# A change to a kernel

A Trainium2 kernel in raw Bass. Each change is traced through the code before it is run; then its result is given, and at the end why.

## The inputs

From the reference program:

~~~python
kernel_name = 'mk_conv_preact_d2_conv_nchw128_r4_fb5ca2'
~~~

The reference program's inputs, by name, type and shape:

~~~text
x: float32 [2, 32, 64, 64]
L0_conv_offset_w: float32 [8, 32, 3, 3]
L0_conv_offset_b: float32 [8]
L0_conv_weight_w: float32 [4, 32, 3, 3]
L0_conv_weight_b: float32 [4]
L0_conv_proj_w: float32 [32, 32, 1, 1]
L0_conv_bn_gamma: float32 [32]
L0_conv_bn_beta: float32 [32]
L1_conv_w_p: float32 [18, 32, 3, 3]
L1_conv_b_p: float32 [18]
L1_conv_w_m: float32 [9, 32, 3, 3]
L1_conv_b_m: float32 [9]
L1_conv_w_conv: float32 [32, 32, 3, 3]
~~~

## The kernel

This version passes the check below. Parts that the changes do not touch are left out, as marked.

~~~python
from contextlib import ExitStack
from itertools import zip_longest
import concourse.bass as bass
from concourse import mybir
ALU = mybir.AluOpType
ACT = mybir.ActivationFunctionType
F32 = mybir.dt.float32
I32 = mybir.dt.int32
U32 = mybir.dt.uint32
AX_X = mybir.AxisListType.X
P = 128
B, C, H, W = 2, 32, 64, 64
HW = H * W
CORNERS = P // C
WP = W + 2
FLAT = (H + 2) * WP
TT = 4
GPIX = TT * P
GROWS = GPIX // W
GB = HW // GPIX
NG = B * GB
Q = 4
QROWS = H // Q
QPIX = QROWS * W
RAWN = QPIX + W + 8
QFLAT = QROWS * WP
PT0 = QPIX // P
PT = 9
FULL = QFLAT // PT
REST = QFLAT % PT
BELOW = (QFLAT + WP - 1) // PT - FULL
# ... lines 32 to 34 left out
XQ = 1224
# ... lines 36 to 38 left out
ROW_OF = (W, WP)
# ... lines 40 to 42 left out
MARGIN = 2 * P
HALVES = [range(a, a + PT0 // 2) for a in (0, PT0 // 2)]
GT = 4
# ... lines 46 to 52 left out
XROWS = H + WROWS
XTOP = REACH1 - 1
HALF = (WROWS + 1) // 2
KEPT = 2 * CORNERS
HEAD = 10
# ... lines 58 to 66 left out
WGROUPS = [bg for unit in UNITS for bg in unit]
NW = TT * len(WGROUPS)
UT = 2 * TT
WLONG = (SIDE + GROWS - 2) * C
# ... lines 71 to 81 stand in the diff
             bias0=1, inner=1)
LATER = dict(fold_proj=P, conv_w1=4 * 32, grid1=27, grid2=27, w4=9 * C, steps1=WROWS, spread=SPREADS * P, wd0=C, wd=C,
             gamma=1, beta=1, bias1=1)
def parts(tile, widths):
    at, views = 0, {}
    for name, n in widths.items():
        views[name] = tile[:, at:at + n]
        at += n
    return views
def build(nc, x, early, later, columns, out):
    with ExitStack() as ctx:
# ... lines 93 to 96 left out
        def sem(name):
            return ctx.enter_context(nc.semaphore(name))
# ... lines 99 to 103 left out
        xq = sb("xq", [P, B, XQ])
        xn = sb("xn", [P, B, FLAT])
# ... lines 106 to 110 left out
        bias = [first_of["bias0"], later_of["bias1"]]
# ... lines 112 to 128 left out
        power = sb("power", [P, 1])
        aff = sb("aff", [P, 3, 2])
        edge = sb("edge", [P, 2])
        trow = sb("trow", [P, Q, PT, P])
        corners = trow[:].rearrange("p q t w -> p (q t w)")[:, 0:Q * PT0 * P].rearrange("p (q t w) -> p q t w", q=Q, t=PT0)
# ... lines 134 to 168 left out
        prow = [flat.rearrange("p (q t c) -> p q t c", q=Q, t=PT0)
                for flat in (sb("prow", [P, Q * PT0 * C])[:], v_flat[:, 1616:1616 + Q * PT0 * C])]
# ... lines 171 to 182 left out
        chat = [flat[:, at:at + SPREADS * GPIX].rearrange("p (k n) -> p k n", k=SPREADS)
                for flat, at in ((shared, BLOCKS1 * GPIX), (columns_of, B * XROWS * C))]
# ... lines 185 to 187 left out
        zero = sb("zero", [P, MARGIN // P * C])
# ... lines 189 to 208 left out
        xn_in = [[sem(f"xn_in{b}{q}") for q in range(Q)] for b in range(B)]
# ... lines 210 to 214 left out
        pads_zero = sem("pads_zero")
        ends_zero = sem("ends_zero")
        margin_out = sem("margin_out")
        dve_step = sem("dve_step")
        slot_taken = sem("slot_taken")
        variance = sem("variance")
# ... lines 221 to 226 stand in the diff
        edge_in = sem("edge_in")
        columns_mm = sem("columns_mm")
        tab_mm = sem("tab_mm")
        tab_copied = sem("tab_copied")
# ... lines 231 to 237 left out
        index = sem("index")
# ... lines 239 to 273 left out
        again = {k: sem(f"again_{k}") for k in (
            "ready", "tab_mm", "tab_copied", "tab_out", "conv_raw", "conv_sb", "conv_mm", "conv_read", "logit",
            "gate", "index", "used", "turned", "ysumT_copied", "y_mm", "step", "taken", "turning")}
        again_arrived = [sem(f"again_arrived{t}") for t in range(TT)]
        anew = {k: sem(f"anew_{k}") for k in (
            "ready", "conv_raw", "conv_sb", "conv_mm", "conv_read", "logit", "gate", "index", "used", "trans",
# ... lines 280 to 282 left out
        AT = {item: m for m, item in enumerate(ITEMS)}
        CONVS = {}
        for kind, i in ITEMS:
            done = sum(len(c) for c in CONVS.values())
            CONVS[kind, i] = [(done + k, bg) for k, bg in enumerate([GATHERED[i]] if kind == "G" else UNITS[i])]
# ... lines 288 to 301 left out
        def small_in(m):
            i, t = m // TT + 2, m % TT
            gather = [("G", i, k) for k in GATHER_OPS[t]] if i < NGA else []
            window = []
            for v, at in WEIGHT_STEPS.items():
                if m in at:
                    j, n = at.index(m), len(at)
# ... lines 309 to 312 left out
        def logits_in(m):
            return [(kind, i) for kind, i, k in small_in(m) if (kind, k) in (("G", 3), ("W", 2))]
# ... lines 315 to 325 left out
        def is_off(eng):
            eng.wait_ge(off_known, 1)
            return eng.value_load(off1_flag[0:1, 0:1])
        def head_view(b, g):
# ... lines 330 to 341 stand in the diff
        SENDS = len(SENT) + 3
        SENDS1 = PT + 3
        AFFINE = {(0, 0): 1, (0, 1): 2, "bn": 3, (1, 0): 4, (1, 1): 5}
        HEADS = {"act": (2, 3), "dve": (0, 1)}
        def column_rows(k):
            v = xcol[0][:, (XTOP + 1) * C:(XTOP + 1 + H) * C].rearrange("p (q r c) -> p r q c", q=Q, c=C)
# ... lines 348 to 351 left out
        def last_rows(tab):
            at = ((Q - 1) * QFLAT + FULL * PT) * P
            return [(bass.AP(tab.tensor, FULL * PT * P, [[PT * P, 1], [QFLAT * P, Q], [1, REST * P]]),
                     trow[FULL:FULL + 1, :, 0:REST, :].rearrange("p q t w -> p q (t w)")),
                    (bass.AP(tab.tensor, at + REST * P, [[PT * P, 1], [1, (PT - REST) * P]]),
                     trow[FULL:FULL + 1, Q - 1, REST:PT, :].rearrange("p t w -> p (t w)")),
                    (bass.AP(tab.tensor, at + PT * P, [[PT * P, BELOW], [1, PT * P]]),
                     trow[FULL + 1:FULL + 1 + BELOW, Q - 1, :, :].rearrange("p t w -> p (t w)"))]
        @block.sync
        def _(sp):
            def load_x(b):
                for q in range(Q):
                    n = QPIX + (W if q < Q - 1 else 0)
                    sp.dma_start(raw[C * q:C * (q + 1), b, 0:n],
                                 x[b].rearrange("c h w -> c (h w)")[:, q * QPIX:q * QPIX + n]).then_inc(x_in[b], 16)
            def load_shifted(b, q, skip=0):
                for g in range(CORNERS):
                    dy, dx = g // 2, g % 2
                    first = dx if q == 0 else 0
                    n = (QROWS - skip) * WP - first
                    src, dst = (1 + skip) * WP + first, (1 - dy + QROWS * q + skip) * WP + first - dx
                    sp.dma_start(xn[C * g:C * (g + 1), b, dst:dst + n],
                                 xq[C * q:C * (q + 1), b, src:src + n]).then_inc(xn_in[b][q], 16)
            def send_rows(tab, ts, done):
                n = len(ts) * P
                sp.dma_start(bass.AP(tab.tensor, ts.start * P, [[PT * P, FULL], [QFLAT * P, Q], [1, n]]),
                             trow[0:FULL, :, ts.start:ts.stop, :].rearrange("p q t w -> p q (t w)")).then_inc(done, 16)
            def send_last_rows(tab, done):
                for ap, rows in last_rows(tab):
                    sp.dma_start(ap, rows).then_inc(done, 16)
            def load_columns(b):
                sp.wait_ge(tab_out[f"1{b}"], 16 * (SENDS1 if b else SENDS))
                sp.wait_ge(xcol_clear, b + 1)
                for h in range(2):
                    src = bass.AP(table[1][b].tensor, (WP + 1) * P, [[P, W], [WP * P, H], [1, C]])
                    dst = xcol[b][W * h:W * (h + 1), (XTOP + 1) * C:(XTOP + 1 + H) * C]
                    sp.dma_start(dst.rearrange("p (r c) -> p r c", c=C), src).then_inc(xcol_in[b], 16)
            def send_corners(b, half, copied, done):
                sp.wait_ge(copied, half.stop)
                sp.dma_start(bass.AP(table[0][b].tensor, half.start * P,
                                     [[PT0 * P, P], [QPIX * P, Q], [1, len(half) * P]]),
                             corners[:, :, half.start:half.stop, :].rearrange("p q t w -> p q (t w)")).then_inc(done, 16)
            def send_pixels(b):
                if b == 0:
                    sp.wait_ge(pixels_in, 1)
                else:
                    sp.wait_ge(tab_copied, NT)
                sp.dma_start(bass.AP(positions[b].tensor, MARGIN * C, [[PT0 * C, P], [QPIX * C, Q], [1, PT0 * C]]),
                             prow[b].rearrange("p q t c -> p q (t c)")).then_inc(tab_out[f"positions{b}"], 16)
            def load_window(n):
                b, g = WGROUPS[n]
                if n >= NWIN:
                    sp.wait_ge(win_used, TT * (n + 1 - NWIN))
                for h in range(2):
                    first = MARGIN - REACH * W + g * GROWS + h - REACH
                    src = bass.AP(positions[b].tensor, first * C, [[W * C, W], [W * C, SIDE], [1, WLONG]])
                    sp.dma_start(window[n % NWIN][W * h:W * (h + 1)], src).then_inc(win_in[n % NWIN], 16)
            for b in range(B):
                load_x(b)
            sp.wait_ge(pads_zero, PADS["zero"])
            for b in range(B):
# ... lines 413 to 435 stand in the diff
            for n in range(NWIN, len(WGROUPS)):
                if WGROUPS[n][0] and not WGROUPS[n - 1][0]:
                    sp.wait_ge(tab_out["positions1"], 16)
                load_window(n)
# ... lines 440 to 446 stand in the diff
                send_rows(table[1][0], ts, tab_out["10"])
# ... lines 448 to 454 stand in the diff
                sp.wait_ge(out_copied, b * GB + i + 1)
                for t in range(TT):
                    sp.dma_start(out[b].rearrange("c h w -> c (h w)")[:, bass.ds(i * GPIX + t * P, P)],
                                 fin[C * t:C * (t + 1), u, :]).then_inc(stored[u], 16)
            for g, rows in ROWS_IN.items():
                for c in rows:
                    sp.wait_ge(tab_copied, NT + PT + c + 1)
# ... lines 462 to 467 left out
            for b in range(B):
                with sp.Fori(0 if b else 3, GB // 2) as i:
                    for u in range(2):
                        store(b, 2 * i + u, u)
            for u in range(2):
                sp.wait_ge(stored[u], 16 * TT * NG // 2)
            with sp.If(is_off(sp)):
                for b in range(B):
                    with sp.Fori(0, GB) as i:
                        sp.wait_ge(anew["out_copied"], b * GB + i + 1)
                        sp.dma_start(out[b].rearrange("c h w -> c (h w)")[:, bass.ds(i * GPIX, GPIX)],
                                     fin_anew).then_inc(anew["stored"], 16)
                sp.wait_ge(anew["stored"], 16 * NG)
        @block.gpsimd
        def _(pool):
            def invert(n, col):
                pool.wait_ge(variance, n)
                nc.gpsimd.tensor_tensor(aff[:, col, 0:1], mv[:, col, 1:2], power[:], ALU.pow).then_inc(inverse, 1)
            def gather(tab, S, slot, t, done, into=got):
                for s in range(S):
                    k = t * S + s
                    pool.indirect_dma_start(into[t][:, s * P:(s + 1) * P], None, tab,
                                            bass.IndirectOffsetOnAxis(ap=idx[:, slot, k:k + 1], axis=0),
# ... lines 491 to 500 stand in the diff
            nc.gpsimd.tensor_copy(prow[0], corners[:, :, :, 0:C]).then_inc(pixels_in, 1)
            invert(2, 1)
            pool.wait_ge(tab_out["00"], 16 * len(HALVES))
            def fetch(g, u):
                pool.wait_ge(index, g + 1)
# ... lines 506 to 511 left out
            with pool.If(is_far(pool)):
                pool.wait_ge(again["tab_out"], 16 * len(HALVES))
                for n, (b, g) in enumerate(AGAIN):
                    pool.wait_ge(again["index"], n + 1)
# ... lines 516 to 521 left out
            def fetch1(b, g, u):
                pool.wait_ge(index, NGA + g + 1)
# ... lines 524 to 534 left out
            with pool.If(is_off(pool)):
                for b in range(B):
                    with pool.Fori(0, GB) as i:
                        pool.wait_ge(anew["index"], b * GB + i + 1)
# ... lines 539 to 543 left out
        def _(act):
            act.dma_start(early_sb[:], early).then_inc(early_in, 16)
            def head(l, b):
                act.wait_ge(affine, AFFINE[l, b])
# ... lines 548 to 553 stand in the diff
                for c in chunks:
                    act.wait_ge(made, n0 + c + 1)
                    nc.scalar.activation(trow[:, :, c, :].rearrange("p q (g c) -> p g q c", g=CORNERS),
                                         banks[(n0 + c) % len(banks)].rearrange("p (g q c) -> p g q c", g=CORNERS, q=Q),
                                         ACT.Copy).then_inc(copied, 1)
            def copy_corners(chunks, made, copied):
                for c in chunks:
                    act.wait_ge(made, c + 1)
                    nc.scalar.activation(corners[:, :, c, :].rearrange("p q (g c) -> p g q c", g=CORNERS),
                                         table_bank[c % len(table_bank)].rearrange("p (g q c) -> p g q c", g=CORNERS, q=Q),
                                         ACT.Copy).then_inc(copied, 1)
            def copy_conv(l, n, k, made, copied, n_turned=None, n_spread=None, N=None, bank=ps_raw):
# ... lines 566 to 571 left out
                nc.scalar.activation(conv_out[k][0:N, :], bank[0:N, :], ACT.Identity,
                                     bias=bias[l][0:N, 0:1]).then_inc(copied, 1)
# ... lines 574 to 579 left out
            def copy_conv0(n):
                copy_conv(0, n, n % 2, conv_raw, conv_sb, AT[CONV_OF[n - 2][0]] + 1 if n >= 2 else None)
            def exps0(item):
                kind, i = item
                if kind == "G":
                    exps(i % 2, AT[item], logit, gate)
                else:
                    act.wait_ge(logit, AT[item] + 1)
                    n = 4 * TT * len(UNITS[i])
                    nc.scalar.activation(wshift[:, i % 2, 1, 0:n], wshift[:, i % 2, 0, 0:n], ACT.Exp).then_inc(gate, 1)
# ... lines 590 to 594 left out
            def copy_pixels1(h):
                act.wait_ge(tab_mm, NC0 + h + 1)
                nc.scalar.activation(prow[1][:, :, HALVES[h].start:HALVES[h].stop, :].rearrange("p q t c -> p t q c"),
                                     pixel_bank.rearrange("p (t q c) -> p t q c", q=Q, c=C),
                                     ACT.Copy).then_inc(tab_copied, 1)
            act.wait_ge(used, TT)
# ... lines 601 to 621 stand in the diff
                    copy_sums0(*kj)
                if m < len(HALVES):
                    copy_pixels1(m)
                for n in CONV_AT.get((m, 1), []):
                    copy_conv0(n)
            with act.If(is_far(act)):
                act.wait_ge(again["ready"], 1)
                copy_corners(range(PT0), again["tab_mm"], again["tab_copied"])
# ... lines 630 to 633 left out
            act.wait_ge(affine, AFFINE["bn"])
# ... lines 635 to 640 left out
            for j in range(2 * B):
                nc.scalar.activation(yq[:, j, :], y_bank[j], ACT.Gelu, bias=aff[:, 2, 1:2],
                                     scale=aff[:, 2, 0:1]).then_inc(gelu, 1)
# ... lines 644 to 649 left out
            copy_rows(CHUNKS[:EARLY_ROWS], NT, tab_mm, tab_copied, (tab_out["00"], 16 * len(HALVES)))
            copy_conv(1, NG, 0, conv_raw, conv_sb, NI)
            copy_rows(CHUNKS[EARLY_ROWS:], NT, tab_mm, tab_copied)
            act.wait_ge(tab_copied, NT + PT)
# ... lines 654 to 668 left out
            def column_weights(g, u, k):
# ... lines 670 to 673 left out
                nc.scalar.activation(chat[u][:, k, 0:N], chat[u][:, k, 0:N], ACT.Relu, bias=1.0,
                                     scale=-1.0).then_inc(chat_in, 1)
# ... lines 676 to 736 left out
        def _(pe):
# ... lines 738 to 746 left out
            def make_columns(k):
                pe.wait_ge(tab_copied, NT + PT)
# ... lines 749 to 754 left out
            def make_corners(b, chunks, copied, made):
                for c in chunks:
                    if c >= len(table_bank):
                        pe.wait_ge(copied, c + 1 - len(table_bank))
                    for g in range(CORNERS):
                        a = g // 2 * W + g % 2 + c
                        last = nc.tensor.transpose(table_bank[c % len(table_bank)][:, g * P:(g + 1) * P],
                                                   raw[:, b, a:a + PT0 * (P - 1) + 1:PT0], idn[:])
                    last.then_inc(made, 1)
            def make_pixels1(h):
                pe.wait_ge(tab_copied, NC0 + h)
                for k, t in enumerate(HALVES[h]):
                    last = nc.tensor.transpose(pixel_bank[:, k * P:(k + 1) * P],
                                               raw[:, 1, t:t + PT0 * (P - 1) + 1:PT0], idn[:])
                last.then_inc(tab_mm, 1)
# ... lines 770 to 780 left out
            def convolve(l, b, r, made, bank=ps_raw):
                N = 3 * S_OF[l]
                v = xn[:, b, :].rearrange("p (r c) -> p r c", c=WP)
# ... lines 784 to 788 left out
            def convolve_apart(l, b, r, made):
                v = xn[:, b, :].rearrange("p (r c) -> p r c", c=WP)
                for k in range(4):
                    ty, tx = 2 * (k // 2), 2 * (k % 2)
                    m, at = min(32, CONV1 - 32 * k), 32 * k
                    last = nc.tensor.matmul(ps_raw[at:at + m, :], wconv[l][:, k, 0:m],
# ... lines 795 to 806 left out
                last.then_inc(made, 1)
            def start_conv(l, n, b, g, spreads=0):
                if b == 0 and g == 0:
                    pe.wait_ge(head_dve, len(HEADS["dve"]) * (l + 1))
# ... lines 811 to 817 stand in the diff
                    pe.wait_ge(chat_abs, SPREADS * spreads)
                convolve_apart(l, b, g * GROWS, conv_raw)
            def end_conv1(g):
                pe.wait_ge(conv_sb, NG + g + 1)
                pe.wait_ge(conv_read, NI + g)
                turn_parts(g % 2, conv_mm)
            def turn_item(item):
# ... lines 825 to 827 left out
                for j, (n, _) in enumerate(CONVS[item]):
# ... lines 829 to 840 left out
            def sum_windows(n):
# ... lines 842 to 845 left out
                for q, a in enumerate(cuts):
# ... lines 847 to 857 left out
            def start_y(b, j):
# ... lines 859 to 861 left out
                if j == 2:
                    pe.wait_ge(tab_copied, NT)
                elif j == 3:
                    pe.wait_ge(conv_sb, NG)
                nc.tensor.matmul(y_bank[j], fold[0:C, :], aff[0:C, b, 1:2].broadcast_to([C, GPIX]), start=True, stop=False)
# ... lines 867 to 917 left out
            with pe.If(flag):
                pe.wait_ge(again["ready"], 1)
                make_corners(1, range(PT0), again["tab_copied"], again["tab_mm"])
                pe.wait_ge(again["tab_copied"], PT0)
# ... lines 922 to 950 left out
            def interpolate(tile, pair):
# ... lines 952 to 961 left out
                for r in range(2):
                    for h in range(2):
                        at, tap, slot = (t + h, 8, t // 2) if pair == 2 else (t, GT + 2 * pair + h, t)
                        top = (g % GB) * GROWS + 2 * at + tap // 3 - 1 + r
# ... lines 966 to 969 left out
            def turn_samples(tile):
# ... lines 971 to 978 left out
                for a in range(0, KEPT, CORNERS):
                    last = nc.tensor.matmul(bank[:, 2 * P:3 * P],
                                            vlast[:, t % 2, a:a + CORNERS, :].rearrange("p w c -> p (w c)"), idn[:],
                                            start=(a == 0),
                                            stop=(a + CORNERS == KEPT), is_transpose=True)
                last.then_inc(v_turned, 1)
                pe.wait_ge(used, NGA * TT + tile + TT + 1)
                for q in range(CORNERS):
                    last = nc.tensor.matmul(bank[:, 0:P], prod[:, t % 2, q * P:(q + 1) * P], idn[:], start=(q == 0),
                                            stop=(q == CORNERS - 1), is_transpose=True)
                last.then_inc(trans, 1)
            def convolve_samples(g, bank, steps_of, tiles):
                pe.wait_ge(trans_copied, TT * g + tiles.stop)
                b = g // GB
                for s in steps_of:
                    for t in tiles:
# ... lines 995 to 999 left out
                        else:
                            q, at = g % GB // 2, g % 2 * GPIX
                            w, m = idn[:, C * q:C * (q + 1)], raw[:, b, at + a:at + z]
# ... lines 1003 to 1005 left out
                    last.then_inc(out_mm, 1)
            pe.wait_ge(columns_in, 32)
            combine(3, 0, 2 * B, later_stats)
# ... lines 1009 to 1015 stand in the diff
            turn_edge(1)
            combine(5, 2, 4, later_stats)
            make_rows(0, CHUNKS[4:EARLY_ROWS], NT, tab_copied, tab_mm)
            start_conv(1, NG, 0, 0)
            make_rows(0, CHUNKS[EARLY_ROWS:], NT, tab_copied, tab_mm)
# ... lines 1021 to 1028 left out
            pe.wait_ge(tab_copied, NT + PT)
# ... lines 1030 to 1035 left out
            for g in range(NG):
# ... lines 1037 to 1040 left out
                        convolve_samples(g - 1, ps_o, range(a, z), range(0, TT))
                conv = (1, NG + g + 3, (g + 3) // GB, (g + 3) % GB, g + 2) if g + 3 < NG else None
                rows = ROWS_IN.get(g, [])
                for t in range(TT):
# ... lines 1045 to 1051 stand in the diff
                    for pair in after[:1]:
                        interpolate(tile + 1, pair)
                    if t == 0 and g + 1 < NG:
                        if g + 2 < NG:
                            pe.wait_ge(conv_sb, NG + g + 3)
                        if rows:
                            pe.wait_ge(tab_copied, NT + PT + rows[0] + 1)
# ... lines 1059 to 1063 left out
                    elif t == 2:
                        fill(2, 4)
                        if rows[1:]:
                            pe.wait_ge(chat_abs, SPREADS * (g + 2))
                            make_rows(1, rows[1:], NT + PT, tab_copied, tab_mm, [ps_raw])
# ... lines 1069 to 1072 left out
                    elif t == 2 and conv:
                        if rows[1:]:
                            pe.wait_ge(tab_copied, NT + PT + rows[1] + 1)
# ... lines 1076 to 1092 left out
            def turn_anew(b, q, h):
                g = h + (b * GB + 2 * q)
                pe.wait_ge(anew["ready"], g + 1)
                convolve(1, b, h * GROWS + q * QROWS, anew["conv_raw"])
# ... lines 1097 to 1121 left out
        def _(dve):
            at = {"step": 0}
            lap = [0]
            chain = [dve_step]
            def mark(ins):
                ins.then_inc(chain[0], 1)
                at["step"] += 1
                return lap[0] + at["step"]
            def link(ins):
                dve.wait_ge(chain[0], mark(ins))
            def loop(start, end, steps_each, body):
                first = at["step"]
                with dve.Fori(start, end) as i:
                    lap[0] = (i - start) * steps_each
                    body(i)
                    assert at["step"] == first + steps_each, at["step"] - first
                lap[0] = 0
                at["step"] = first + (end - start) * steps_each
            def aggregate(n, col, bank, chunks):
                dve.wait_ge(stats_mm, n)
                link(nc.vector.bn_aggr(mv[:, col, :], bank[:, 0:6 * chunks].rearrange("p (k n) -> p k n", n=6)))
                nc.vector.tensor_scalar(mv[:, col, 1:2], mv[:, col, 1:2], BN_EPS if col == 2 else GN_EPS,
                                        None, ALU.add).then_inc(variance, 1)
            def finish_affine(n, col):
                scale, shift = aff[:, col, 0:1], aff[:, col, 1:2]
                dve.wait_ge(inverse, n)
                if col == 2:
                    link(nc.vector.tensor_tensor(scale, scale, gam[:], ALU.mult))
                ins = nc.vector.scalar_tensor_tensor(out=shift, in0=mv[:, col, 0:1], scalar=-1.0, in1=scale,
                                                     op0=ALU.mult, op1=ALU.mult)
                if col == 2:
                    link(ins)
                    ins = nc.vector.tensor_tensor(shift, bet[:], shift, ALU.add)
                ins.then_inc(affine, 1)
            def normalise(l, b):
                dve.wait_ge(affine, AFFINE[l, b])
                dve.wait_ge(pads_zero, PADS["xq"])
                nc.vector.tensor_scalar(inside(b), pixels(b), aff[:, b, 0:1], aff[:, b, 1:2],
# ... lines 1160 to 1169 stand in the diff
                nc.vector.tensor_scalar(xq[:, b, 1:1 + W], later_stats[:, GPIX // 2:GPIX // 2 + W], edge[:, 0:1],
                                        edge[:, 1:2], ALU.mult, ALU.add).then_inc(edge_in, 1)
            usual = dict(conv_mm=conv_mm, conv_read=conv_read, logit=logit, gate=gate, index=index)
            def coordinates(l, g, slot, n, on, taps=None):
# ... lines 1174 to 1181 left out
                nc.vector.tensor_tensor(co, ps_conv[l][:, 0:TT, 0:3 * D],
                                        grid[2 if taps else l][:].unsqueeze(1).broadcast_to([P, TT, 3 * D]),
                                        ALU.add).then_inc(on["conv_read"], 1)
                dve.wait_ge(on["conv_read"], n + 1)
                part = co[:, :, D:D + S] if l == 0 else co[:, :, 0:S]
                ins = nc.vector.tensor_tensor(part, part,
                                              rowpos[:, bass.ds(g * TT, TT)].unsqueeze(2).broadcast_to([P, TT, S]),
                                              ALU.add)
# ... lines 1190 to 1202 left out
            def indices(l, slot, n, on, taps=None):
# ... lines 1204 to 1208 left out
                link(nc.vector.tensor_scalar(rowidx[:, 0:N], fl[:, 0:N], float(ROW_OF[l]), None, ALU.mult))
                nc.vector.tensor_tensor(idx[:, slot, 0:N], rowidx[:, 0:N], fl[:, N:2 * N],
                                        ALU.add).then_inc(on["index"], 1)
            def softmax(slot, n, on):
                dve.wait_ge(on["gate"], n + 1)
                m = mod[:, slot, 0:4 * TT].rearrange("p (t s) -> p t s", s=4)
                link(nc.vector.tensor_reduce(soft[:, 1, :], m, AX_X, ALU.add))
                link(nc.vector.reciprocal(soft[:, 2, :], soft[:, 1, :]))
                link(nc.vector.tensor_tensor(modn[:, 0:4 * TT].rearrange("p (t s) -> p t s", s=4), m,
                                             soft[:, 2, :].unsqueeze(2).broadcast_to([P, TT, 4]), ALU.mult))
# ... lines 1219 to 1254 left out
            def next_places(g, u, k, made):
# ... lines 1256 to 1267 left out
                elif k == 1:
                    nc.vector.tensor_tensor(co, ps_conv[1][:, :, 0:3 * D],
                                            grid[1][:].unsqueeze(1).broadcast_to([P, TT, 3 * D]),
                                            ALU.add).then_inc(conv_read, 1)
                elif k == 2:
                    dve.wait_ge(conv_read, n + 1)
                    part = co[:, :, 0:GT]
                    nc.vector.tensor_tensor(part, part,
                                            rowpos[:, bass.ds(g * TT, TT)].unsqueeze(2).broadcast_to([P, TT, GT]),
                                            ALU.add).then_inc(logit, 1)
# ... lines 1278 to 1307 left out
                elif k == 11:
                    dve.wait_ge(index, NGA + g)
# ... lines 1310 to 1327 left out
                elif k == 15:
                    dve.wait_ge(chain[0], made["row"])
                    nc.vector.tensor_tensor(idx[:, u, 0:N], rowidx[:, 0:N], fl[:, N:2 * N],
                                            ALU.add).then_inc(index, 1)
# ... lines 1332 to 1338 left out
            def weigh_rows(g, t, u, first, between=lambda k: None):
                tile = g * TT + t
                for pair in pairs_of(t):
# ... lines 1342 to 1353 left out
                    nc.vector.tensor_tensor(
# ... lines 1355 to 1357 left out
                        hats_of.unsqueeze(3).broadcast_to([P, 2, WROWS, C]), ALU.mult).then_inc(v_read, 1)
# ... lines 1359 to 1361 left out
                nc.vector.tensor_tensor(vprod[:, t % 2, 0:half, :], vprod[:, t % 2, 0:half, :],
                                        vprod[:, t % 2, HALF:WROWS, :], ALU.add).then_inc(v_added, 1)
                if t % 2 == 0:
                    nc.vector.tensor_tensor(vlast[:, :, 0:WROWS - KEPT, :], vlast[:, :, 0:WROWS - KEPT, :],
                                            vlast[:, :, KEPT:WROWS, :], ALU.add).then_inc(v_added, 1)
            def next_gather_places(i, k, made):
# ... lines 1368 to 1374 left out
                if k == 0:
                    dve.wait_ge(conv_mm, n + 1)
                    nc.vector.tensor_tensor(co, ps_conv[0][:, 0:TT, :], grid[0][:].unsqueeze(1).broadcast_to([P, TT, 12]),
                                            ALU.add).then_inc(conv_read, 1)
# ... lines 1379 to 1408 left out
                elif k == 9:
                    dve.wait_ge(index, i)
# ... lines 1411 to 1433 left out
                elif k == 15:
                    dve.wait_ge(chain[0], made["row"])
                    nc.vector.tensor_tensor(idx[:, u, 0:N], rowidx[:, 0:N], fl[:, N:2 * N],
                                            ALU.add).then_inc(index, 1)
# ... lines 1438 to 1444 left out
            def next_window_weights(v, k, made):
# ... lines 1446 to 1471 left out
                elif k == 3:
                    dve.wait_ge(logit, n + 1)
                    dve.wait_ge(chain[0], made["low"])
                    nc.vector.scalar_tensor_tensor(out=at_unit, in0=around, scalar=-float(HI_OF[0]), in1=at_unit,
                                                   op0=ALU.add, op1=ALU.max).then_inc(conv_read, 1)
# ... lines 1477 to 1507 left out
                elif k == 12:
                    dve.wait_ge(chain[0], made["hat"])
                    made["hats"] = mark(nc.vector.tensor_tensor(
                        square, side[:, 0:N, :].unsqueeze(3).broadcast_to([P, N, SIDE, SIDE]),
                        side[:, N:2 * N, :].unsqueeze(2).broadcast_to([P, N, SIDE, SIDE]), ALU.mult))
                elif k == 13:
                    dve.wait_ge(chain[0], made["hats"])
                    made["hats"] = mark(nc.vector.tensor_tensor(taps[:, :, 0:2, :], taps[:, :, 0:2, :],
                                                                taps[:, :, 2:4, :], ALU.add))
                elif k == 14:
# ... lines 1518 to 1520 left out
                    made["wwgt"] = mark(nc.vector.tensor_tensor(wwgt[:, v % 2, 0:T, :], taps[:, :, 0, :],
                                                                taps[:, :, 1, :], ALU.add))
            def weigh_window(n):
# ... lines 1524 to 1528 left out
                nc.vector.tensor_tensor(
                    wprod[t % 2].rearrange("p (y x c) -> p y x c", y=SIDE, c=C),
                    window[n // TT % NWIN][:, :, 2 * t * C:(2 * t + SIDE) * C].rearrange("p y (x c) -> p y x c", c=C),
                    wwgt[:, v % 2, at_tile, :].rearrange("p (y x) -> p y x", y=SIDE).unsqueeze(3).broadcast_to(
                        [P, SIDE, SIDE, C]), ALU.mult).then_inc(win_used, 1)
            def weigh(S, t, slot, come, n_come, done, came=got_all, into=prod):
                dve.wait_ge(come, n_come)
                nc.vector.tensor_tensor(
# ... lines 1537 to 1539 left out
                    ALU.mult).then_inc(done, 1)
            def weigh_corners(g, t, u):
                dve.wait_ge(arrived[1][t], 16 * GT * (g + 1))
                nc.vector.tensor_tensor(
                    prod[:, t % 2, :].rearrange("p (k s c) -> p s k c", k=CORNERS, c=C),
                    got[t].rearrange("p (s k c) -> p s k c", s=GT, c=C),
                    wgt[:, u, 4 * GT * t:4 * GT * (t + 1)].rearrange("p (s k) -> p s k", s=GT).unsqueeze(3).broadcast_to(
                        [P, GT, CORNERS, C]), ALU.mult).then_inc(used, 1)
# ... lines 1548 to 1550 left out
            def scale_fold(b):
                dve.wait_ge(affine, AFFINE[0, b])
                nc.vector.tensor_scalar(fold_of[b][:], fold[:, 0:C], aff[:, b, 0:1], None, ALU.mult).then_inc(fold_scaled, 1)
# ... lines 1554 to 1559 left out
                last.then_inc(stats_in, 1)
            nc.vector.memset(far[:], 0.0).then_inc(used, TT)
            nc.vector.memset(raw[:, :, QPIX + W:RAWN], 0.0).then_inc(ends_zero, 1)
            nc.vector.memset(raw[C * (Q - 1):P, :, QPIX:QPIX + W], 0.0).then_inc(ends_zero, 1)
# ... lines 1564 to 1578 stand in the diff
            coordinates(0, GATHERED[1][1], 1, AT["G", 1], usual)
            indices(0, 1, AT["G", 1], usual)
            corner_weights(0, 1, AT["G", 1], usual)
            dve.wait_ge(chain[0], first["wwgt"])
# ... lines 1583 to 1588 left out
            for m in range(STEPS):
# ... lines 1590 to 1594 left out
                def between(place):
                    for kind, i, k in ops[place * len(ops) // gaps:(place + 1) * len(ops) // gaps]:
                        if kind == "G":
# ... lines 1598 to 1600 left out
                for place, n in enumerate(windows):
# ... lines 1602 to 1625 left out
            with dve.If(flag):
                main = at["step"]
                chain[0], at["step"] = again["step"], 0
# ... lines 1629 to 1647 left out
            def add_layer0(b):
                for h in range(2):
# ... lines 1650 to 1652 left out
                    nc.vector.tensor_tensor(view, view, yq[:, j, :], ALU.add).then_inc(added, 1)
# ... lines 1654 to 1812 left out
~~~

## The check

Each version is built for the chip and then run in the instruction-level simulator with its race detector on. The run must end, and the outputs must be finite and agree with the reference within bounds. A version can fail by a data race, a semaphore race, a deadlock, NaN or inf, wrong values, a read of memory that it has not written, or a refusal by the build. The simulator fills memory that was never written with NaN and refuses most reads of bytes that still belong to an earlier tile.

## Change 1, to the kernel above

~~~diff
--- before.py
+++ after.py
@@ -71,11 +71,11 @@
 ITEMS = [("G", 0), ("W", 0), ("G", 1), ("W", 1), ("G", 2), ("W", 2), ("G", 3), ("W", 3), ("W", 4), ("W", 5)]
 NI = len(ITEMS)
 EARLY_CONVS = 6
-TURN_AT = {(0, 1): [("G", 2)], (1, 1): [("W", 2)], (4, 1): [("G", 3)], (5, 1): [("W", 3)], (7, 1): [("W", 4)],
+TURN_AT = {(0, 1): [("G", 2)], (2, 0): [("W", 2)], (4, 1): [("G", 3)], (5, 1): [("W", 3)], (7, 1): [("W", 4)],
            (9, 1): [("W", 5)]}
-CONV_AT = {(0, 0): [6], (0, 1): [7], (1, 0): [8], (2, 0): [9], (2, 1): [10], (5, 0): [11], (6, 0): [12], (6, 1): [13],
+CONV_AT = {(0, 0): [6], (1, 0): [7], (1, 1): [8], (2, 1): [9], (3, 0): [10], (5, 0): [11], (6, 0): [12], (6, 1): [13],
            (8, 0): [14], (8, 1): [15]}
-WEIGHT_STEPS = {1: (0, 1), 2: (2, 3, 4), 3: (6, 7), 4: (8, 9), 5: (10, 11, 12)}
+WEIGHT_STEPS = {1: (0, 1), 2: (3, 4), 3: (6, 7), 4: (8, 9), 5: (10, 11, 12)}
 FOLD_AT = 1
 FAR_AT = 13
 EARLY = dict(ident=2 * P, conv_w0=4 * 32, conv_fold=27, grid0=12, rows=NG * TT, rooms=len(UNITS) * 2 * UT, steps=SIDE,
@@ -221,6 +221,8 @@
         inverse = sem("inverse")
         affine = sem("affine")
         norm_xq = sem("norm_xq")
+        shift_act = sem("shift_act")
+        shift_dve = sem("shift_dve")
         head_act = sem("head_act")
         head_dve = sem("head_dve")
         edge_mm = sem("edge_mm")
@@ -330,12 +332,18 @@
             dy, dx = g // 2, g % 2
             v = xn[C * g:C * (g + 1), b, :].rearrange("p (r c) -> p r c", c=WP)
             return v[:, 1 - dy:1 - dy + HEAD, 1 - dx:1 - dx + W]
+        def shifted_view(b, g, q, skip=0):
+            dy, dx = g // 2, g % 2
+            v = xn[C * g:C * (g + 1), b, :].rearrange("p (r c) -> p r c", c=WP)
+            return v[:, 1 - dy + q * QROWS + skip:1 - dy + (q + 1) * QROWS, 1 - dx:1 - dx + W]
+        SHIFTED_DVE = [(0, 0), (0, 1)]
+        SHIFTED_ACT = [(0, 2), (0, 3), (1, 0), (1, 1), (1, 2), (1, 3)]
         def inside(b):
             return xq[:, b, 0:(QROWS + 2) * WP].rearrange("p (r c) -> p r c", c=WP)[:, 1:1 + QROWS, 1:1 + W]
         def pixels(b):
             return raw[:, b, 0:QPIX].rearrange("p (r c) -> p r c", c=W)
         ROWS_IN = {1: [0], 2: [1, 2], 3: [3, 4], 4: [5, 6], 5: [7, 8]}
-        PADS = {name: n + 1 for n, name in enumerate(("zero", "power", "xq", "xn0", "xn1", "xn"))}
+        PADS = {"zero": 1, "power": 2, "xn": 5, "xq": 6}
         EARLY_ROWS = 7
         NC0 = PT0
         NT = NC0 + len(HALVES)
@@ -413,23 +421,14 @@
                 for r in (0, MARGIN + HW):
                     sp.dma_start(positions[b][r:r + MARGIN, :].rearrange("(p t) c -> p (t c)", p=P),
                                  zero[:]).then_inc(margin_out, 16)
-            sp.wait_ge(pads_zero, PADS["xn"])
-            sp.wait_ge(norm_xq, 1)
-            load_shifted(0, 0, HEAD)
-            load_shifted(0, 1)
             send_corners(0, HALVES[0], tab_copied, tab_out["00"])
-            load_shifted(0, 2)
             send_corners(0, HALVES[1], tab_copied, tab_out["00"])
             send_pixels(0)
-            load_shifted(0, 3)
             sp.dma_start(later_sb[:], later).then_inc(later_in, 16)
             sp.wait_ge(margin_out, 64)
             sp.wait_ge(tab_out["positions0"], 16)
             for n in range(NWIN):
                 load_window(n)
-            sp.wait_ge(norm_xq, 2)
-            for q in range(Q):
-                load_shifted(1, q)
             send_pixels(1)
             for k in range(2):
                 sp.dma_start(conv_out[k][CONV1:P, :], columns).then_inc(columns_in, 16)
@@ -440,7 +439,7 @@
             with sp.If(is_far(sp)):
                 for half in HALVES:
                     send_corners(1, half, again["tab_copied"], again["tab_out"])
-            sp.wait_ge(norm_xq, 3)
+            sp.wait_ge(norm_xq, 1)
             load_shifted(0, 0, HEAD)
             for k, ts in enumerate(SENT):
                 sp.wait_ge(tab_copied, NT + ts.stop)
@@ -448,7 +447,7 @@
                 if k < 2:
                     load_shifted(0, 1 + k)
             load_shifted(0, 3)
-            sp.wait_ge(norm_xq, 4)
+            sp.wait_ge(norm_xq, 2)
             for q in range(Q):
                 load_shifted(1, q)
             def store(b, i, u):
@@ -491,10 +490,11 @@
                                             ).then_inc(done, 16)
             nc.gpsimd.memset(zero[:], 0.0).then_inc(pads_zero, 1)
             nc.gpsimd.memset(power[:], -0.5).then_inc(pads_zero, 1)
+            nc.gpsimd.memset(xn[:, :, 0:W], 0.0).then_inc(pads_zero, 1)
+            nc.gpsimd.memset(xn[:, :, W:W + H * WP].rearrange("p b (r c) -> p b r c", c=WP)[:, :, :, 0:3],
+                             0.0).then_inc(pads_zero, 1)
+            nc.gpsimd.memset(xn[:, :, H * WP + 1:FLAT], 0.0).then_inc(pads_zero, 1)
             nc.gpsimd.memset(xq[:], 0.0).then_inc(pads_zero, 1)
-            nc.gpsimd.memset(xn[:, 0, 0:(HEAD + 1) * WP], 0.0).then_inc(pads_zero, 1)
-            nc.gpsimd.memset(xn[:, 1, 0:WP], 0.0).then_inc(pads_zero, 1)
-            nc.gpsimd.memset(xn[:, :, H * WP - 1:FLAT], 0.0).then_inc(pads_zero, 1)
             pool.wait_ge(pads_zero, PADS["power"])
             invert(1, 0)
             pool.wait_ge(tab_copied, PT0)
@@ -548,6 +548,12 @@
                 for g in HEADS["act"]:
                     nc.scalar.activation(head_view(b, g), pixels(b)[0:C, 0:HEAD, :], ACT.Identity,
                                          bias=aff[0:C, b, 1:2], scale=aff[0:C, b, 0:1]).then_inc(head_act, 1)
+            def shift(b, q, corners=range(CORNERS)):
+                act.wait_ge(affine, AFFINE[0, b])
+                at = slice(C * q, C * (q + 1))
+                for g in corners:
+                    nc.scalar.activation(shifted_view(b, g, q), pixels(b)[at], ACT.Identity, bias=aff[at, b, 1:2],
+                                         scale=aff[at, b, 0:1]).then_inc(shift_act, 1)
             def copy_rows(chunks, n0, made, copied, earlier=None, banks=table_bank):
                 if earlier is not None:
                     act.wait_ge(*earlier)
@@ -601,21 +607,27 @@
             nc.scalar.activation(warm[:], far[:, 0:1], ACT.Identity)
             copy_corners(range(0, 4), tab_mm, tab_copied)
             act.wait_ge(early_in, 16)
-            act.wait_ge(pads_zero, PADS["xn0"])
+            act.wait_ge(pads_zero, PADS["xn"])
             head(0, 0)
             copy_conv0(0)
             copy_corners(range(4, PT0), tab_mm, tab_copied)
             exps0(ITEMS[0])
             copy_conv0(1)
             copy_conv0(2)
+            shift(0, 2, range(0, 2))
             copy_conv0(3)
             exps0(ITEMS[1])
+            shift(0, 2, range(2, CORNERS))
+            shift(0, 3, range(0, 2))
+            exps0(ITEMS[2])
+            shift(0, 3, range(2, CORNERS))
             copy_conv0(4)
-            exps0(ITEMS[2])
             copy_conv0(5)
             for m in range(STEPS):
                 for n in CONV_AT.get((m, 0), []):
                     copy_conv0(n)
+                if m < Q:
+                    shift(1, m)
                 for item in logits_in(m):
                     exps0(item)
                 for kj in finished_in(m):
@@ -811,7 +823,12 @@
                     pe.wait_ge(head_act, len(HEADS["act"]) * (l + 1))
                 else:
                     for q in quarters_of(g):
-                        pe.wait_ge(xn_in[b][q], 16 * CORNERS * (l + 1))
+                        if l == 1:
+                            pe.wait_ge(xn_in[b][q], 16 * CORNERS)
+                        elif (b, q) in SHIFTED_DVE:
+                            pe.wait_ge(shift_dve, CORNERS * (SHIFTED_DVE.index((b, q)) + 1))
+                        else:
+                            pe.wait_ge(shift_act, CORNERS * (SHIFTED_ACT.index((b, q)) + 1))
                 if n >= 1:
                     pe.wait_ge(conv_sb, n)
                 if spreads:
@@ -1009,7 +1026,7 @@
             pe.wait_ge(variance, 3)
             turn_edge(0)
             combine(4, 0, 2, later_stats)
-            pe.wait_ge(norm_xq, 3)
+            pe.wait_ge(norm_xq, 1)
             pe.wait_ge(edge_in, 1)
             pe.wait_ge(gelu, 2 * B)
             make_rows(0, CHUNKS[:4], NT, tab_copied, tab_mm)
@@ -1045,7 +1062,7 @@
                     tile = g * TT + t
                     after = pairs_of(t + 1) if tile + 1 < NG * TT else range(0)
                     if g == 1 and t == 0:
-                        pe.wait_ge(norm_xq, 4)
+                        pe.wait_ge(norm_xq, 2)
                     if t == 0 and rows:
                         pe.wait_ge(conv_sb, NG + g + 3)
                         make_rows(1, rows[:1], NT + PT, tab_copied, tab_mm, [ps_raw])
@@ -1160,10 +1177,15 @@
                                         ALU.mult, ALU.add).then_inc(norm_xq, 1)
             def head(l, b):
                 dve.wait_ge(affine, AFFINE[l, b])
-                dve.wait_ge(pads_zero, PADS["xn0"])
+                dve.wait_ge(pads_zero, PADS["xn"])
                 for g in HEADS["dve"]:
                     nc.vector.tensor_scalar(head_view(b, g), pixels(b)[0:C, 0:HEAD, :], aff[0:C, b, 0:1],
                                             aff[0:C, b, 1:2], ALU.mult, ALU.add).then_inc(head_dve, 1)
+            def shift(b, q, skip=0):
+                at = slice(C * q, C * (q + 1))
+                for g in range(CORNERS):
+                    nc.vector.tensor_scalar(shifted_view(b, g, q, skip), pixels(b)[at, skip:, :], aff[at, b, 0:1],
+                                            aff[at, b, 1:2], ALU.mult, ALU.add).then_inc(shift_dve, 1)
             def normalise_edge(b):
                 link(nc.vector.tensor_scalar(edge[:], aff[:, b, :], inner[:, 0:1], None, ALU.mult))
                 dve.wait_ge(edge_mm, b + 1)
@@ -1564,15 +1586,15 @@
             all_statistics(0)
             aggregate(1, 0, first_stats, 2 * Q)
             finish_affine(1, 0)
-            normalise(0, 0)
             head(0, 0)
             all_statistics(1)
+            shift(0, 0, HEAD)
+            shift(0, 1)
             coordinates(0, 0, 0, 0, usual)
             indices(0, 0, 0, usual)
             aggregate(2, 1, first_stats, 2 * Q)
             corner_weights(0, 0, 0, usual)
             finish_affine(2, 1)
-            normalise(0, 1)
             first = {}
             for k in range(15):
                 next_window_weights(0, k, first)
~~~

### Trace

1. The hunks in diff order.
   - Schedule tables: `TURN_AT` moves W2 to (2,0). `CONV_AT` moves conv copies 7 to 10. `WEIGHT_STEPS[2]` drops step 2.
   - New semaphores `shift_act` and `shift_dve`.
   - New `shifted_view`, `SHIFTED_DVE`, `SHIFTED_ACT`; `PADS` becomes zero 1, power 2, xn 5, xq 6.
   - SP: the layer-0 `load_shifted` DMAs and their `norm_xq`/`pads_zero` waits go; layer 1 waits `norm_xq` 1 and 2 instead of 3 and 4.
   - Pool: the `xn` memsets change form and precede the one of `xq`.
   - ACT: new `shift`, called for (0,2), (0,3) and image 1; `exps0(ITEMS[2])` moves ahead of `copy_conv0(4)`.
   - PE: `start_conv` waits on the shift semaphores for layer 0, on `xn_in` at 64 for layer 1; two `norm_xq` numbers change.
   - DVE: new `shift` for (0,0) from row 10 and for (0,1); the layer-0 `normalise` calls go.

2. Pads: are all zero positions of `xn` written? WP = 66, FLAT = 4356. `0:W` zeroes row 0, columns 0..63. The second memset covers flat 64+66r+{0,1,2}, r = 0..63, that is columns 64 and 65 of row r and column 0 of row r+1. The third covers 4225..4355, row 64 from column 1 and row 65. Corner dy=0 holds pixels in rows 1..64 and dy=1 in rows 0..63; dx=0 uses columns 1..64, dx=1 columns 0..63. The remaining cells are pixels for every corner, so nothing is left unwritten once the heads and shifts land.

3. Do the memsets that overlap pixel cells come before the pixel writes? The three xn memsets bring `pads_zero` from 2 to 5. ACT has `act.wait_ge(pads_zero, PADS["xn"])` before `head(0, 0)`, and its shifts follow on that queue. DVE's `head` has the same wait before its shifts. That closes the overlap.

4. Operands: `shifted_view(b, g, q)` writes partitions 32g..32g+31 from 32q..32q+31 with `aff[at, ...]` on the input's partitions. Each DVE shift has one SBUF tensor input, and its pointer scalars share that input's quadrant. The last view, q = 3 and dy = 0, ends at row 65 of 66, in bounds. DVE `shift(0, 0, HEAD)` writes rows 10..15 (dy=1) or 11..16 (dy=0); the heads write the ten rows before, so they are disjoint.

5. `xn_in` in layer 1: four DMAs per quarter, each 16, make 64, and `16 * CORNERS` is 64. `norm_xq` was incremented twice by the removed calls, so 3 and 4 become 1 and 2. The numbers agree.

6. Later writes of `raw` by `add_layer0` against the new ACT reads: the operand is `yq`, which ACT's Gelu produces after the shifts on its own queue, and the Trainium skill calls ScalarE strict FIFO. The wait inside `add_layer0` is left out.

7. Semaphore order for shifts. ACT issues (0,2) in two halves, (0,3) in two halves, then (1,0)..(1,3). Thresholds in `start_conv` are 4, 8, 12, 16, 20, 24 in the same order. DVE issues (0,0), (0,1), thresholds 4 and 8. The counts match, so what remains is where ACT stands when PE needs them.

8. Convs by index. From `CONVS` and `ITEMS`, G has one group each. There are 4 G and 6 W items, `CONV_AT` ends at 15, and layer 1 begins at n = NG = 16, so W items carry 12 groups. UT = 2*TT indicates units of two. Hence n=0 is G0, n=1,2 W0, n=3 G1, n=4,5 W1, n=6 G2, n=7,8 W2. The group names in UNITS and GATHERED are left out.

9. Which quarters does a group read? HEAD = 10 matches the rows of group 0: eight rows with `ty` 0 or 2 give xn rows 8g..8g+9. A 3x3 conv of output rows 24..31 (g = 3) needs input row 32, which is quarter 2, at xn row 33 for dy=0 and 32 for dy=1. Groups 0, 1, 2 of image 0 reach row 25 at most, inside quarters 0 and 1. Those three are the only groups in either image free of quarter 2 or later ACT shifts; any image-1 group needs at least 12 in `shift_act`. `quarters_of` is left out, but for group 3 it must include quarter 2, or the conv would read rows that nothing orders.

10. ACT by hand: `copy_conv0(0)`, corners, `exps0(ITEMS[0])`, `copy_conv0(1)`, `copy_conv0(2)`, `shift(0, 2, range(0, 2))` giving `shift_act` = 2, then `copy_conv0(3)`. Only after it come `exps0(ITEMS[1])` and `shift(0, 2, range(2, CORNERS))`, which would give 4.

11. Can conv 3 have run by then? Convs 0..3 cover four distinct groups, and only three groups avoid ACT's shifts. So at least one of these convs waits in `start_conv` on `pe.wait_ge(shift_act, CORNERS * (...index + 1))`, at least 4. The only exception is (0,0), which is one of the three. With the mildest order, conv 3 is that one: PE waits for 4 while the counter holds 2. `copy_conv0(3)` reads `ps_raw` after `conv_raw`, which conv 3 increments, so ACT waits on PE, and PE on ACT's next instructions. An earlier such conv only stops the queues sooner.

12. Could anything else raise `shift_act`? Its only increments are in ACT's `shift`. DVE increments `shift_dve`. Nothing breaks the cycle. In the old code SP's DMAs raised `xn_in` independently of ACT's place.

13. Image 1: copy 7 at (1,0) follows `shift(1, 0)` of m=0; copy 8 at (1,1) follows `shift(1, 1)`; copy 10 at (3,0) follows `shift(1, 2)`. If units run in image order these would close, but the run would not reach them.

14. Weighing: pads, operands and counts close. The cycle between `copy_conv0(3)` on ACT and `start_conv` on PE does not depend on timing; it rests on unprinted group names only through a counting argument over four distinct groups. The forecast is a hang.

Verdict before the run: it deadlocks (chance of passing: 10 in 100).

### Result

The version deadlocked.

~~~text
DeadlockException: Deadlock detected!
simulate(): machine quiescent with 8 timeline(s) still parked — deadlock:
  Core 0: PE waits for ACT, ACT waits for PE.
  The program has branches, so an instruction said to be still to come may never run.
  Core 0: PE is stuck at I-2835 (EventSemaphore, just before kernel.py:806): shift_act (Sem124) is 0 and must be >= 4. ACT I-1889 (Activation, kernel.py:555) would add 1, but comes 2 instructions after I-1886, where ACT is stuck; 23 more instructions would add to it.
  Core 0: ACT is stuck at I-1886 (EventSemaphore, just before kernel.py:578): conv_raw (Sem138) is 2 and must be >= 3. PE I-2839 (Matmult, kernel.py:806) would add 1, but comes 4 instructions after I-2835, where PE is stuck; 29 more instructions would add to it.
  Core 0: DVE is stuck at I-7936 (TensorReduce, kernel.py:1483): conv_mm (Sem140) is 1 and must be >= 2. PE I-2850 (Matmult, kernel.py:848) would add 1, but comes 13 instructions after I-2835, where PE is stuck; 24 more instructions would add to it.
  Core 0: SP is stuck at I-81 (DMACopy, kernel.py:407): tab_copied (Sem132) is 8 and must be >= 10. ACT I-1924 (Activation, kernel.py:603) would add 1, but comes 25 instructions after I-1886, where ACT is stuck; 19 more instructions would add to it.
  Core 0: PL is stuck at I-412 (EventSemaphore, just before kernel.py:488): index (Sem144) is 1 and must be >= 2. DVE I-7983 (TensorTensor, kernel.py:1232) would add 1, but comes 26 instructions after I-7936, where DVE is stuck; 8 more instructions would a
~~~

## Trying a fix

Steps 9 to 11 found this cycle, and the message sets it one conv earlier: PE waits for `shift_act` at 4 with 0 counted, while ACT waits for `conv_raw` at 3 with 2 counted, in `copy_conv0(2)`, ahead of `shift(0, 2, range(0, 2))`. All eight image-0 shifts must precede that copy.

~~~diff
--- before.py
+++ after.py
@@ -614,12 +614,10 @@
             exps0(ITEMS[0])
             copy_conv0(1)
+            shift(0, 2)
+            shift(0, 3)
             copy_conv0(2)
-            shift(0, 2, range(0, 2))
             copy_conv0(3)
             exps0(ITEMS[1])
-            shift(0, 2, range(2, CORNERS))
-            shift(0, 3, range(0, 2))
             exps0(ITEMS[2])
-            shift(0, 3, range(2, CORNERS))
             copy_conv0(4)
             copy_conv0(5)
~~~

The eight image-0 shifts wait only for `affine` at 1, already reached by `head(0, 0)`, so `shift_act` gets to 8 before ACT waits for conv 2. Counts and thresholds stay the same. What remains is what the hang hid: `exps0(ITEMS[2])` ahead of `copy_conv0(4)` needs PE to turn G1 before conv 5, and the image-1 shifts in the step loop must match the left-out group order. Both look likely to hold. Chance of passing: 72 in 100.

The patched version passed the check.

The run confirms the order up to its end, the image-1 shifts included; the patched version was not run on a chip. It cures the cycle but adds more order than shown necessary. "All eight image-0 shifts must precede that copy" says more than the message shows: the wait it names asks for 4, the corners of (0, 2). Placing (0, 3) there guesses at the left-out `quarters_of`, and gives up the interleaving of the image-0 shifts with conv copies and `exps0`.

## Why change 1 failed

The rule is from the code: an instruction that raises a semaphore must not stand behind a wait, on the same queue, which needs that raise. ScalarE is strict FIFO in the Trainium skill, so a chip would hang too (not run).

Before the change SP's `load_shifted` filled these quarters and raised `xn_in`; from ACT it needed only corner copies, which stand ahead of `copy_conv0(1)`.

The trace in hindsight. Steps 10 and 11 decided it: ACT's issue order against the threshold 4. One sentence of step 12 is false, that the old DMAs raised `xn_in` independently of ACT's place. On SP `load_shifted(0, 2)` stood behind `send_corners(0, HALVES[0], tab_copied, tab_out["00"])`, which waits for `tab_copied` 4 from ACT, and `load_shifted(0, 3)` behind the same wait for 8. Those corner copies precede `copy_conv0(1)` on ACT, so the old order closed no cycle and the forecast does not rest on that sentence.

Step 11's "counter holds 2" was stated only for the mildest order; the run stopped one conv sooner with the counter at 0, which the same step allowed. Steps 8, 9 and 11 rest on the left-out `UNITS`, `GATHERED` and `quarters_of`, bridged by counting four distinct groups.

Step 6 stayed open over the left-out wait in `add_layer0`. The check of the patched version ended clean with it, which settles nothing for a chip. Step 13 was out of reach of the failing run; the patched version ran through those copies and its image-1 order closed no cycle.

To carry over. When work that another engine waits for moves from DMAs onto a compute queue which itself waits on that engine, list the queue in order and check that each raise precedes every wait that depends on it, here all four corners of a quarter before the copy of the first conv that reads it.
